# Narrower working widths in the Gram elimination loop (VectorE and TensorE) and in the GpSimd sign recursion

A Trainium2 kernel in raw Bass, reviewed for correctness before it was run.

## The reference

~~~python
import numpy as np
import jax
import jax.numpy as jnp
def _softmax(x, axis=-1):
    return jax.nn.softmax(x, axis=axis)
def _gelu(x):
    return jax.nn.gelu(x, approximate=True)
def _silu(x):
    return jax.nn.silu(x)
def _sigmoid(x):
    return jax.nn.sigmoid(x)
def _layernorm(x, axis=-1, eps=1e-05):
    m = jnp.mean(x, axis=axis, keepdims=True)
    v = jnp.var(x, axis=axis, keepdims=True)
    return (x - m) / jnp.sqrt(v + eps)
def _scatter_add(tgt, idx, src, axis=0):
    return tgt.at[idx].add(src)
def _segment_sum(src, seg, n):
    return jax.ops.segment_sum(src, seg, n)
kernel_name = 'mk_cond_seq_d2_seqx_r8_bf2983'
def setup_inputs(seed: int=0):
    np.random.seed(seed)
    _w = jnp.asarray
    def _rec_inputs():
        import jax
        import jax.numpy as jnp
        _rk = jax.random.key(seed)
        x = 1.648e-05 + 1 * jax.random.normal(jax.random.fold_in(_rk, 1), (8, 256, 144), jnp.float32)
        _lenS = 256 - jax.random.randint(jax.random.fold_in(_rk, 7), (8,), 0, max(1, 256 // 4) + 1, jnp.int32)
        _lenS2 = 256 - jax.random.randint(jax.random.fold_in(_rk, 8), (8,), 0, max(1, 256 // 4) + 1, jnp.int32)
        cond_1152 = 0.00914911 + 1.00357 * jax.random.normal(jax.random.fold_in(_rk, 11), (8, 144), jnp.float32)
        return (x, cond_1152)
    x, cond_1152 = _rec_inputs()
    def _L0_cond_setup():
        import jax, jax.numpy as jnp
        import numpy as np
        B, L, C = (8, 128, 144)
        H = 16
        D = C // H
        FF = int(C * 4.0)
        EPS = 1e-06
        def _layernorm(x):
            mu = jnp.mean(x, axis=-1, keepdims=True)
            var = jnp.mean(jnp.square(x - mu), axis=-1, keepdims=True)
            return (x - mu) * jax.lax.rsqrt(var + EPS)
        def _modulate(x, shift, scale):
            return x * (1.0 + scale) + shift
        def _attention(h, W_qkv, b_qkv, W_proj, b_proj):
            b, l, c = h.shape
            qkv = h @ W_qkv + b_qkv
            qkv = qkv.reshape(b, l, 3, H, D)
            q, k, v = (qkv[:, :, 0], qkv[:, :, 1], qkv[:, :, 2])
            scale = D ** (-0.5)
            scores = jnp.einsum('blhd,bmhd->bhlm', q * scale, k)
            attn = jax.nn.softmax(scores, axis=-1)
            o = jnp.einsum('bhlm,bmhd->blhd', attn, v).reshape(b, l, c)
            return o @ W_proj + b_proj
        key = jax.random.key(seed)
        ks = jax.random.split(key, 12)
        s = 0.02
        return {'x': jax.random.normal(ks[0], (B, L, C), jnp.float32), 'c': jax.random.normal(ks[1], (B, 1, C), jnp.float32), 'W_qkv': jax.random.normal(ks[2], (C, 3 * C), jnp.float32) * s, 'b_qkv': jnp.zeros((3 * C,), jnp.float32), 'W_proj': jax.random.normal(ks[3], (C, C), jnp.float32) * s, 'b_proj': jnp.zeros((C,), jnp.float32), 'W_fc1': jax.random.normal(ks[4], (C, FF), jnp.float32) * s, 'b_fc1': jnp.zeros((FF,), jnp.float32), 'W_fc2': jax.random.normal(ks[5], (FF, C), jnp.float32) * s, 'b_fc2': jnp.zeros((C,), jnp.float32), 'W_ada': jax.random.normal(ks[6], (C, 6 * C), jnp.float32) * s, 'b_ada': jnp.zeros((6 * C,), jnp.float32)}
    _L0_cond_all = _L0_cond_setup()
    _L0_cond_in = {k: v for k, v in _L0_cond_all.items() if k in ('W_qkv', 'b_qkv', 'W_proj', 'b_proj', 'W_fc1', 'b_fc1', 'W_fc2', 'b_fc2', 'W_ada', 'b_ada')}
    del _L0_cond_all
    def _L1_cond_setup():
        import jax, jax.numpy as jnp
        import numpy as np
        from jax.scipy.linalg import expm
        N, D, COND_DIM = (144, 64, 144)
        B, T = (16, 128)
        def _rotation(cond, W, b):
            v = jax.nn.silu(cond) @ W.T + b
            iu, ju = jnp.triu_indices(D, k=1)
            A = jnp.zeros((cond.shape[0], D, D), dtype=v.dtype)
            A = A.at[:, iu, ju].set(v).at[:, ju, iu].set(-v)
            return expm(A)
        key = jax.random.key(seed)
        k1, k2, k3, k4, k5 = jax.random.split(key, 5)
        x = jax.random.normal(k1, (B, T, N), dtype=jnp.float32)
        cond = jax.random.normal(k2, (B, COND_DIM), dtype=jnp.float32)
        P = jax.random.normal(k3, (N, D), dtype=jnp.float32)
        n_skew = D * (D - 1) // 2
        bound = 1.0 / np.sqrt(COND_DIM)
        W = jax.random.uniform(k4, (n_skew, COND_DIM), minval=-bound, maxval=bound, dtype=jnp.float32)
        b = jax.random.uniform(k5, (n_skew,), minval=-bound, maxval=bound, dtype=jnp.float32)
        return {'x': x, 'cond': cond, 'P': P, 'W': W, 'b': b}
    _L1_cond_all = _L1_cond_setup()
    _L1_cond_in = {k: v for k, v in _L1_cond_all.items() if k in ('P', 'W', 'b')}
    del _L1_cond_all
    return {'x': x, 'cond_1152': cond_1152, 'L0_cond_W_qkv': _L0_cond_in['W_qkv'], 'L0_cond_b_qkv': _L0_cond_in['b_qkv'], 'L0_cond_W_proj': _L0_cond_in['W_proj'], 'L0_cond_b_proj': _L0_cond_in['b_proj'], 'L0_cond_W_fc1': _L0_cond_in['W_fc1'], 'L0_cond_b_fc1': _L0_cond_in['b_fc1'], 'L0_cond_W_fc2': _L0_cond_in['W_fc2'], 'L0_cond_b_fc2': _L0_cond_in['b_fc2'], 'L0_cond_W_ada': _L0_cond_in['W_ada'], 'L0_cond_b_ada': _L0_cond_in['b_ada'], 'L1_cond_P': _L1_cond_in['P'], 'L1_cond_W': _L1_cond_in['W'], 'L1_cond_b': _L1_cond_in['b']}
def reference(x, cond_1152, L0_cond_W_qkv, L0_cond_b_qkv, L0_cond_W_proj, L0_cond_b_proj, L0_cond_W_fc1, L0_cond_b_fc1, L0_cond_W_fc2, L0_cond_b_fc2, L0_cond_W_ada, L0_cond_b_ada, L1_cond_P, L1_cond_W, L1_cond_b):
    import jax
    import jax.numpy as jnp
    def _L0_cond_ref(x, c, W_qkv, b_qkv, W_proj, b_proj, W_fc1, b_fc1, W_fc2, b_fc2, W_ada, b_ada):
        import jax, jax.numpy as jnp
        import numpy as np
        B, L, C = (8, 128, 144)
        H = 16
        D = C // H
        FF = int(C * 4.0)
        EPS = 1e-06
        def _layernorm(x):
            mu = jnp.mean(x, axis=-1, keepdims=True)
            var = jnp.mean(jnp.square(x - mu), axis=-1, keepdims=True)
            return (x - mu) * jax.lax.rsqrt(var + EPS)
        def _modulate(x, shift, scale):
            return x * (1.0 + scale) + shift
        def _attention(h, W_qkv, b_qkv, W_proj, b_proj):
            b, l, c = h.shape
            qkv = h @ W_qkv + b_qkv
            qkv = qkv.reshape(b, l, 3, H, D)
            q, k, v = (qkv[:, :, 0], qkv[:, :, 1], qkv[:, :, 2])
            scale = D ** (-0.5)
            scores = jnp.einsum('blhd,bmhd->bhlm', q * scale, k)
            attn = jax.nn.softmax(scores, axis=-1)
            o = jnp.einsum('bhlm,bmhd->blhd', attn, v).reshape(b, l, c)
            return o @ W_proj + b_proj
        ada = jax.nn.silu(c) @ W_ada + b_ada
        shift_msa, scale_msa, gate_msa, shift_mlp, scale_mlp, gate_mlp = jnp.split(ada, 6, axis=-1)
        h = _modulate(_layernorm(x), shift_msa, scale_msa)
        x = x + gate_msa * _attention(h, W_qkv, b_qkv, W_proj, b_proj)
        h = _modulate(_layernorm(x), shift_mlp, scale_mlp)
        mlp = jax.nn.gelu(h @ W_fc1 + b_fc1, approximate=True) @ W_fc2 + b_fc2
        x = x + gate_mlp * mlp
        return x
    def _L1_cond_ref(x, cond, P, W, b):
        import jax, jax.numpy as jnp
        import numpy as np
        from jax.scipy.linalg import expm
        N, D, COND_DIM = (144, 64, 144)
        B, T = (16, 128)
        def _rotation(cond, W, b):
            v = jax.nn.silu(cond) @ W.T + b
            iu, ju = jnp.triu_indices(D, k=1)
            A = jnp.zeros((cond.shape[0], D, D), dtype=v.dtype)
            A = A.at[:, iu, ju].set(v).at[:, ju, iu].set(-v)
            return expm(A)
        U, _ = jnp.linalg.qr(P)
        R = _rotation(cond, W, b)
        z = jnp.einsum('btn,nd->btd', x, U)
        z_rot = jnp.einsum('btd,bde->bte', z, R)
        x_rot = x + jnp.einsum('btd,nd->btn', z_rot - z, U)
        return x_rot
    x = _L0_cond_ref(x, cond_1152[:, None, :], L0_cond_W_qkv, L0_cond_b_qkv, L0_cond_W_proj, L0_cond_b_proj, L0_cond_W_fc1, L0_cond_b_fc1, L0_cond_W_fc2, L0_cond_b_fc2, L0_cond_W_ada, L0_cond_b_ada)
    x = _L1_cond_ref(x, cond_1152, L1_cond_P, L1_cond_W, L1_cond_b)
    return x
_drawn_inputs = setup_inputs
def setup_inputs(seed=0):
    import zlib
    import numpy as np
    out = dict(_drawn_inputs(seed))
    spreads = {'L0_cond_b_qkv': (0.0, 0.8),
     'L0_cond_b_proj': (0.0, 0.503),
     'L0_cond_b_fc1': (0.0, 0.8),
     'L0_cond_b_fc2': (0.0, 0.49),
     'L0_cond_b_ada': (0.0, 0.503)}
    factors = {'L0_cond_W_qkv': 8.0,
     'L0_cond_W_proj': 8.0,
     'L0_cond_W_fc1': 5.329,
     'L0_cond_W_fc2': 4.932,
     'L0_cond_W_ada': 2.719}
    for name, (base, spread) in spreads.items():
        noise = np.random.default_rng([zlib.crc32(name.encode()), seed]).standard_normal(out[name].shape)
        drawn = base * np.exp(spread * noise) if base else spread * noise
        out[name] = jnp.asarray(drawn.astype(out[name].dtype))
    for name, factor in factors.items():
        out[name] = (out[name] * factor).astype(out[name].dtype)
    return out
~~~

## The kernel before

This version passed the check below.

Parts that the change does not touch are left out, as marked.

~~~python
from contextlib import ExitStack
import concourse.bass as bass
from concourse import mybir
F32 = mybir.dt.float32
BF16 = mybir.dt.bfloat16
ACT = mybir.ActivationFunctionType
ALU = mybir.AluOpType
AX = mybir.AxisListType
def cond_seq_program(nc, x, cond, w_qkv, b_qkv, w_proj, b_proj, w_fc1, b_fc1, w_fc2, b_fc2,
                     w_ada, b_ada, p_mat, w_rot, b_rot, out):
    B, L, C = x.shape
    H = 16
    D = C // H
    FF = w_fc1.shape[1]
    R = p_mat.shape[1]
    NV = w_rot.shape[0]
    LT = L // 128
    NT = B * LT
    CB = C - 128
    QC = 96
    NQ = 2 * C // QC
    FC = FF // 128
    FL = FF - 128 * FC
    G = H // 4
    SR = 6 * CB + 3
    KS = 96
    ATT_SCALE = float(D) ** -0.5
    ATT_EPS = 1e-6
    SQUARINGS = 14
    BP = B // 2
    VR = 16
    VP = NV // VR
    Q_RUNS = [(0, 0, 1, 3), (3, 1, 1, 2), (5, 2, 1, 1)]
    K_RUNS = [(5, 0, 1, 1), (3, 0, 2, 1), (0, 0, 3, 1)]
    ctx = ExitStack()
    with ctx:
        def sb(name, shape, dt=F32):
            return ctx.enter_context(nc.sbuf_tensor(name, shape, dt))
        def pb(name, shape, dt=F32):
            return ctx.enter_context(nc.psum_tensor(name, shape, dt))
        def sem(name):
            return ctx.enter_context(nc.semaphore(name))
        scr_ada = nc.dram_tensor("scr_ada", [B, 6 * C], F32, kind="Internal").ap()
        scr_v = nc.dram_tensor("scr_v", [B, NV], F32, kind="Internal").ap()
        scr_qk = nc.dram_tensor("scr_qk", [3, 2 * C, L], BF16, kind="Internal").ap()
# ... lines 46 to 154 left out
        S = {}
# ... lines 156 to 159 left out
        A_STAGES = {"X": 0, "P": 0, "S": 0, "M": 1, "F": 2, "N": 2}
        A_USES = {6: [("sq00", "S"), ("hT", "N"), ("sq01", "S"), ("qk01", "F"), ("nmT", "M"), ("tt0", "P"), ("oc", "P")],
                  7: [("oT0", "X"), ("oT1", "X"), ("oT2", "X"), ("oT3", "X"), ("qk2", "F"), ("tt1", "P"), ("proj", "P")]}
        A_FIRST, A_LAST = -2, B - 1
        B_STAGES = {"R": -2, "D": 0, "U": 1, "N": 2}
        B_USES = {6: [("x2T", "R"), ("w", "R"), ("hT", "N")], 7: [("z", "R"), ("fc2", "D")]}
        B_FIRST, B_LAST = -2, B + 1
        class Shared:
# ... lines 168 to 171 left out
            def at(self, name, b):
                bank, i, offset = self.where[name]
                return bank, (b - offset - self.first) * self.n[bank] + self.base[bank] + i
            def claim(self, pe, name, b):
                bank, k = self.at(name, b)
                if not (isinstance(k, int) and k == 0):
                    pe.wait_ge(s(f"bank{bank}_drained"), k)
                return misc[bank]
            def filled(self, ins, name):
                ins.then_inc(s(f"bank{self.where[name][0]}_filled"), 1)
            def skip(self, pe, name, b):
                self.claim(pe, name, b)
                pe.sem_inc(s(f"bank{self.where[name][0]}_filled"), 1)
                pe.sem_inc(s(f"bank{self.where[name][0]}_drained"), 1)
            def await_fill(self, eng, name, b):
                bank, k = self.at(name, b)
                eng.wait_ge(s(f"bank{bank}_filled"), k + 1)
                return misc[bank]
            def drained(self, ins, name):
                ins.then_inc(s(f"bank{self.where[name][0]}_drained"), 1)
            def await_drain(self, eng, name, b):
                bank, k = self.at(name, b)
                eng.wait_ge(s(f"bank{bank}_drained"), k + 1)
        def settled(eng, name):
            eng.sem_inc(s(f"{name}_passed"), 1)
        UA = Shared(A_STAGES, A_USES, A_FIRST, {6: 0, 7: 0})
        UB = Shared(B_STAGES, B_USES, B_FIRST, {bank: (A_LAST - A_FIRST + 1) * len(names) for bank, names in A_USES.items()})
        def real(b):
            return not isinstance(b, int) or 0 <= b < B
        def squares(t):
            return not isinstance(t, int) or 0 <= t < SQUARINGS // 2
        def later(b):
            return not isinstance(b, int) or b > 0
        def run(eng, first, last, lo, hi, turn):
            for t in range(first, lo):
                turn(t, t % 2)
            with eng.Fori(0, (hi - lo) // 2) as i:
                for u in range(2):
                    turn(i * 2 + (lo + u), (lo + u) % 2)
            for t in range(hi, last + 1):
                turn(t, t % 2)
        UNROLLED = 4
        def eliminations(eng, step, between, last=8):
            for k in range(8 * UNROLLED):
                step(k // 8, k % 8)
                for work in between.get(k, ()):
                    work()
            with eng.Fori(0, R // 8 - 1 - UNROLLED) as i:
                for u in range(8):
                    step(i + UNROLLED, u)
            for u in range(last):
                step(R // 8 - 1, u)
        A_TURNS = (A_FIRST, A_LAST, 1, 5)
        B_TURNS = (B_FIRST, B_LAST, 2, 6)
        block = ctx.enter_context(nc.Block())
        values_psum = pst[0][:, 0:2, :].rearrange("p a l -> p (a l)")[:, 0:LT * C]
        def blocks(bank):
            return bank[:, 0:2, :].rearrange("p a (b n) -> p (a b) n", n=2 * R)
        ROTATED = [(0, 3, pst[1][0:R, 0:2, :].rearrange("p a l -> p (a l)")),
                   (3, 3, pst[1][0:R, 2:4, :].rearrange("p a l -> p (a l)")),
                   (6, B - 6, ps[1][0:R, :])]
        @block.sync
        def _(sp):
            sp.sem_inc(s("out_written"), 32)
            sp.dma_start(pa[:, :], p_mat[0:128, :]).then_inc(s("p_loaded"), 16)
            sp.dma_start(pbm[:, :], p_mat[128:C, :]).then_inc(s("p_loaded"), 16)
            sp.dma_start(csb[:, :], cond).then_inc(s("cond_loaded"), 16)
# ... lines 239 to 321 left out
            def turn_b(t, par):
                if real(t + 2):
                    modulation(t + 2, par, 3 * C, t + 2 + B)
                if real(t - 2):
# ... lines 326 to 329 left out
                    settled(sp, "sp")
                    sp.dma_start(out[bass.ds(b, 1)].rearrange("a (t p) c -> p (a t) c", p=128), osb[:, par, :, :]).then_inc(s("out_written"), 16)
            modulation(0, 0, 0, 0)
            run(sp, *A_TURNS, turn_a)
# ... lines 334 to 336 left out
        def _(pool):
            def zero_then_select(t, view, pattern, base, fill, name):
                nc.gpsimd.memset(t, 0.0).then_inc(s(name), 1)
                pool.wait_ge(s(name), 1)
                nc.gpsimd.affine_select(out=view, in_=view, compare_op=ALU.not_equal, fill=fill, base=base,
                                        pattern=pattern, channel_multiplier=1).then_inc(s(name), 1)
            zero_then_select(ident[:, :], ident[:, :], [[-1, 128]], 0, 1.0, "ident_ready")
            nc.gpsimd.memset(silu[:, C:C + 1], 1.0).then_inc(s("ones_ready"), 1)
            nc.gpsimd.memset(up[:, :, :], 0.0).then_inc(s("up_zeroed"), 1)
            nc.gpsimd.memset(ub[:, :, :], 0.0).then_inc(s("ub_zeroed"), 1)
            zero_then_select(gm[:, :], gm[:, R + 1:2 * R + 1], [[-1, R]], 0, 1.0, "gm_ready")
            for i in range(2):
                zero_then_select(ew[:, i, :], ew[:, i, :], [[-1, R]], -1, 1.0, f"ew{i}_ready")
                pool.wait_ge(s(f"ew{i}_ready"), 2)
                nc.gpsimd.memset(ew[0:1, i, R - 1:R], 1.0).then_inc(s(f"ew{i}_ready"), 1)
            nc.gpsimd.memset(sgn[:, :], -1.0).then_inc(s("signs_set_up"), 1)
            nc.gpsimd.memset(q1[:, :, R:R + 1], 0.0).then_inc(s("signs_set_up"), 1)
            zero_then_select(half_i[:, :, :], half_i[:, :, :], [[0, BP], [-1, 2 * R]], 0, 0.5, "half_ready")
            nc.gpsimd.memset(hr[:, :, 6 * CB:SR], 1.0).then_inc(s("h_one"), 1)
            nc.gpsimd.memset(otok[:, :, C:C + 1], 1.0).then_inc(s("h_one"), 1)
            nc.gpsimd.memset(qs[:, :, :, :], 0.0).then_inc(s("stacks_zeroed"), 1)
            nc.gpsimd.memset(ks[0:KS, :, :, :], 0.0).then_inc(s("stacks_zeroed"), 1)
            pool.wait_ge(s("stacks_zeroed"), 2)
            nc.gpsimd.memset(ks[KS:128, :, :, :], 1.0).then_inc(s("stacks_zeroed"), 1)
            pool.wait_ge(s("stacks_zeroed"), 3)
            nc.gpsimd.memset(ve[:, :, :, :, :], 0.0).then_inc(s("ve_zeroed"), 1)
            pool.wait_ge(s("ve_zeroed"), 1)
            nc.gpsimd.memset(ve[:, :, :, :, D:D + 1], 1.0).then_inc(s("ve_zeroed"), 1)
            pool.wait_ge(s("ident_ready"), 2)
            nc.gpsimd.tensor_copy(identb[:, :], ident[:, :]).then_inc(s("identb_ready"), 1)
            def by_channel(src, dst):
                for k in range(2):
                    nc.gpsimd.tensor_copy(dst[:, C * k:C * k + C].rearrange("p (d h) -> p d h", h=H),
                                          src[:, C * k:C * k + C].rearrange("p (h d) -> p d h", d=D)).then_inc(s("wqk_ready"), 1)
            pool.wait_ge(s("wqkv_loaded"), 48)
            pool.wait_ge(s("mlp_loaded"), 96)
            for n, (w, at, width) in enumerate(((wqkv_b, 0, 3 * C), (wfc1_b, 3 * C, FF))):
                cols = slice(at, at + width)
                nc.gpsimd.tensor_copy(wpart[:, 0, cols], w[:, :]).then_inc(s("wpart_ready"), 1)
                pool.wait_ge(s("wpart_ready"), 2 * n + 1)
                nc.gpsimd.tensor_tensor(wrest[:, cols], w[:, :], wpart[:, 0, cols], ALU.subtract).then_inc(s("wpart_ready"), 1)
            pool.wait_ge(s("wpart_ready"), 4)
            nc.gpsimd.tensor_copy(wpart[:, 1, :], wrest[:, :]).then_inc(s("wpart_ready"), 1)
            pool.wait_ge(s("wpart_ready"), 5)
            nc.gpsimd.tensor_tensor(wpart[:, 2, :], wrest[:, :], wpart[:, 1, :], ALU.subtract).then_inc(s("wpart_ready"), 1)
            by_channel(wqkv_a, wqk_a)
            pool.wait_ge(s("signs_set_up"), 2)
            pool.wait_ge(s("q_ready"), 2)
            with pool.Fori(0, R // 8) as i:
                for u in range(8):
                    done = i * 72 + 9 * u
                    def finished(ins):
                        ins.then_inc(s("sign_step"), 1)
                    def then(ins, k, fixed=False):
                        finished(ins)
                        pool.wait_ge(s("sign_step"), done + k)
                        if fixed:
                            settled(pool, "sign_step")
                    old, new = q1[:, u % 2, :], q1[:, 1 - u % 2, 0:R]
                    col = bass.ds(i * 8 + u, 1)
                    then(nc.gpsimd.tensor_tensor(q1m[:, :], old, ident[0:R, col].to_broadcast([R, R + 1]), ALU.mult), 1, True)
                    then(nc.gpsimd.partition_all_reduce(q1r[:, :], q1m[:, :], R, bass.bass_isa.ReduceOp.add), 2, True)
                    then(nc.gpsimd.tensor_scalar(sgn[:, 1:2], q1r[:, 0:1], 0.0, 0.5, ALU.is_lt, ALU.subtract), 3, True)
                    then(nc.gpsimd.tensor_tensor(pm[:, col], sgn[:, 1:2], q1r[:, 0:1], ALU.subtract), 4, True)
                    finished(nc.gpsimd.tensor_tensor(sgn[:, 2:3], pm[:, col], pm[:, col], ALU.mult))
                    nc.gpsimd.tensor_tensor(sgn[:, 3:4], old[:, 0:1], pm[:, col], ALU.mult).then_inc(s("sign_column"), 1)
                    pool.wait_ge(s("sign_step"), done + 5)
                    finished(nc.gpsimd.tensor_tensor(sgn[:, 4:5], sgn[:, 2:3], sgn[:, 0:1], ALU.pow))
                    pool.wait_ge(s("sign_step"), done + 6)
                    pool.wait_ge(s("sign_column"), i * 8 + u + 1)
                    then(nc.gpsimd.tensor_tensor(sgn[:, 5:6], sgn[:, 3:4], sgn[:, 4:5], ALU.mult), 7)
                    then(nc.gpsimd.tensor_tensor(q1u[:, :], q1r[:, 1:R + 1], sgn[:, 5:6].to_broadcast([R, R]), ALU.mult), 8)
                    then(nc.gpsimd.tensor_tensor(new, old[:, 1:R + 1], q1u[:, :], ALU.add), 9)
        @block.scalar
        def _(act):
            act.sem_inc(s("exp_done"), 2)
            act.wait_ge(s("cond_loaded"), 16)
            nc.scalar.activation(cexp[:, :], csb[:, :], ACT.Exp, scale=-1.0).then_inc(s("cexp_ready"), 1)
            def siluT():
                act.wait_ge(s("siluT_filled"), 1)
                nc.scalar.copy(siluT_a[:, :], ps[0][:, 0:B]).then_inc(s("siluT_ready"), 1)
                nc.scalar.copy(siluT_b[:, :], ps[0][0:CB + 1, B:2 * B]).then_inc(s("siluT_ready"), 1)
            def conditioning():
                act.wait_ge(s("ada_filled"), 1)
                for i in range(4):
                    n = 6 * C // 4
                    nc.scalar.copy(ada[:, n * i:n * i + n], ps[1][32 * i:32 * i + B, 0:n]).then_inc(s("ada_copied"), 1)
            def wrT(i, a):
                def copy():
                    name, dst, bank, k = ("wrTa", wrT_a, misc[6 + i % 2], 128) if a else ("wrTb", wrT_b, ps[i % 2], CB)
                    act.wait_ge(s(f"{name}_filled"), i + 1)
                    nc.scalar.copy(dst[0:k, :].rearrange("k (p r) -> k r p", r=VR)[:, 4 * i:4 * i + 4, :],
                                   bank[0:k, 0:4 * VP].rearrange("k (r p) -> k r p", p=VP)).then_inc(s(f"{name}_ready"), 1)
                return copy
            def v_quarter(i):
                def copy():
                    act.wait_ge(s("v_filled"), 1)
                    nc.scalar.copy(vsb[:, 504 * i:504 * i + 504], m6[32 * i:32 * i + B, 0:504]).then_inc(s("v_ready"), 1)
                return copy
            def ln_root():
                act.wait_ge(s("lnv_ready"), 1)
                nc.scalar.activation(lns[:, :], lnv[:, :], ACT.Sqrt).then_inc(s("lns_ready"), 1)
            def eliminated(i, u):
                act.wait_ge(s("inv_filled"), i * 8 + u + 1)
                nc.scalar.copy(gm[:, R + 1:2 * R + 1], pst[1][0:R, 0, 0:R]).then_inc(s("inv_step"), 1)
            act.wait_ge(s("gm_ready"), 2)
            act.sem_inc(s("inv_step"), 1)
# ... lines 444 to 449 left out
            def evac_hT(u, b, slot):
                m = u.await_fill(act, "hT", b)
                if u is UA and (not isinstance(b, int) or b >= 2):
                    act.wait_ge(s("values_filled"), b - 1)
                if u is UB and (not isinstance(b, int) or b >= 2):
                    act.wait_ge(s("fc1_filled"), b - 1)
                nc.scalar.copy(hTa[:, slot, :], m[:, 0:L])
# ... lines 457 to 518 left out
            def turn_b(t, par):
# ... lines 520 to 525 left out
                if real(t + 1):
                    b = t + 1
                    act.wait_ge(s("fc1_filled"), b + 1)
                    slot = (par + 1) % 2
                    if not isinstance(b, int) or b >= 2:
                        UB.await_drain(act, "fc2", b - 2)
                    nc.scalar.activation(gT[:, slot, 0:FC, :], pst[slot][:, :, :], ACT.Gelu_apprx_tanh)
# ... lines 533 to 537 left out
        def _(dve):
            steps = [0]
            def then(ins, name="dve_step"):
                steps[0] += 1
                ins.then_inc(s("dve_step"), 1)
                dve.wait_ge(s("dve_step"), steps[0])
            dve.sem_inc(s("max_done"), 2)
            def silu_of_cond():
                dve.wait_ge(s("cexp_ready"), 1)
                then(nc.vector.tensor_scalar(cden[:, :], cexp[:, :], 1.0, None, ALU.add))
                then(nc.vector.reciprocal(crec[:, :], cden[:, :]))
                nc.vector.tensor_tensor(silu[:, 0:C], csb[:, :], crec[:, :], ALU.mult).then_inc(s("silu_ready"), 1)
            def conditioning():
                dve.wait_ge(s("ada_copied"), 4)
                for i in (1, 4):
                    nc.vector.tensor_scalar(ada[:, C * i:C * i + C], ada[:, C * i:C * i + C], 1.0, None, ALU.add).then_inc(s("ada_ready"), 1)
            def tile_statistics(tiles):
                for t in tiles:
                    nc.vector.bn_stats(bst[:, t, :], xin[:, t, :]).then_inc(s("bn_done"), 1)
            def tile_aggregates(tiles, done):
                dve.wait_ge(s("bn_done"), done)
                for t in tiles:
                    nc.vector.bn_aggr(mv[:, t, :], bst[:, t, :]).then_inc(s("bn_done"), 1)
            def variance(n):
                dve.wait_ge(s("bn_done"), 2 * NT * n)
                nc.vector.tensor_scalar(lnv[:, :], mv[:, :, 1], ATT_EPS, None, ALU.add).then_inc(s("lnv_ready"), 1)
            def deviation(n):
                dve.wait_ge(s("lns_ready"), n)
                then(nc.vector.reciprocal(lnr[:, :], lns[:, :]))
                then(nc.vector.tensor_tensor(lnt[:, :], lnr[:, :], lnr[:, :], ALU.mult))
                then(nc.vector.tensor_tensor(lnu[:, :], lnt[:, :], lnv[:, :], ALU.mult))
                then(nc.vector.tensor_scalar(lnt[:, :], lnu[:, :], -0.5, 1.5, ALU.mult, ALU.add))
                then(nc.vector.tensor_tensor(rstd[:, :], lnt[:, :], lnr[:, :], ALU.mult))
            dve.wait_ge(s("gm_ready"), 2)
            dve.wait_ge(s("gram_filled"), 1)
            then(nc.vector.tensor_copy(gm[:, 0:R], pst[0][0:R, 0, 0:R]))
            nc.vector.tensor_copy(pT[:, :], pst[1][0:R, 0, 0:C]).then_inc(s("pT_ready"), 1)
            for i in range(2):
                dve.wait_ge(s(f"ew{i}_ready"), 3)
            then(nc.vector.reciprocal(rp[:, :], gm[0:1, 0:1]))
            nc.vector.tensor_scalar(ew[0:1, 0, 0:R - 1], gm[0:1, 1:R], rp[0:1, 0:1], -1.0, ALU.mult, ALU.mult).then_inc(s("ew_set"), 1)
            state = pst[0][0:R, 0, 1:R + 1]
            def eliminated(i, u):
                dve.wait_ge(s("elim_filled"), i * 8 + u + 1)
                nc.vector.reciprocal(rp[:, :], state[0:1, 0:1]).then_inc(s("pivot"), 1)
                nc.vector.tensor_copy(gm[:, 0:R], state)
                dve.wait_ge(s("pivot"), i * 8 + u + 1)
                nc.vector.tensor_scalar(ew[0:1, (u + 1) % 2, 0:R - 1], state[0:1, 1:R], rp[0:1, 0:1], -1.0,
                                        ALU.mult, ALU.mult).then_inc(s("ew_set"), 1)
            def loaded_statistics(i):
                def work():
                    if i == 0:
                        dve.wait_ge(s("x_loaded"), 32)
                    tile_statistics(range(2 * i, 2 * i + 2))
                return work
            between = {0: [silu_of_cond], 6: [conditioning], 27: [lambda: variance(1)], 29: [lambda: deviation(1)]}
            between |= {15 + i: [loaded_statistics(i)] for i in range(8)}
            between |= {23 + i: [lambda i=i: tile_aggregates(range(4 * i, 4 * i + 4), NT)] for i in range(4)}
            eliminations(dve, eliminated, between, last=7)
            dve.wait_ge(s("linvT_filled"), 1)
            nc.vector.tensor_copy(linvT[:, :], pst[1][0:R, 0, 0:R]).then_inc(s("linvT_ready"), 1)
            dve.wait_ge(s("qtu_filled"), 1)
            then(nc.vector.tensor_copy(qtu[:, :], pst[0][0:R, 0, 0:C]))
            then(nc.vector.tensor_tensor(qsq[:, :], qtu[:, :], qtu[:, :], ALU.mult))
            nc.vector.tensor_reduce(qn[:, 0:1], qsq[:, :], AX.X, ALU.add).then_inc(s("qn_ready"), 1)
            dve.wait_ge(s("qn_root"), 1)
            then(nc.vector.reciprocal(qn[:, 2:3], qn[:, 1:2]))
            then(nc.vector.tensor_tensor(qn[:, 3:4], qn[:, 2:3], qn[:, 2:3], ALU.mult))
            then(nc.vector.tensor_tensor(qn[:, 4:5], qn[:, 3:4], qn[:, 0:1], ALU.mult))
            then(nc.vector.tensor_scalar(qn[:, 5:6], qn[:, 4:5], -0.5, 1.5, ALU.mult, ALU.add))
            then(nc.vector.tensor_tensor(qn[:, 6:7], qn[:, 5:6], qn[:, 2:3], ALU.mult))
            nc.vector.tensor_scalar(qt[:, :], qtu[:, :], qn[:, 6:7], None, ALU.mult).then_inc(s("qt_ready"), 1)
            dve.wait_ge(s("q_filled"), 1)
            then(nc.vector.tensor_copy(qa[:, :], pst[1][:, 0, 0:R]))
            nc.vector.tensor_copy(qb[:, :], pst[1][0:CB, 0, R:2 * R]).then_inc(s("q_ready"), 1)
            nc.vector.tensor_scalar(q1[:, 0, 0:R], qa[0:R, :], 0.5, None, ALU.mult).then_inc(s("q_ready"), 1)
            def scaled_matrix():
                dve.wait_ge(s("up_loaded"), 16 * (R - 1))
# ... lines 616 to 619 left out
                dve.wait_ge(s("upT_filled"), 1)
                then(nc.vector.tensor_tensor(q0[:, :, :], ub[:, :, :], blocks(pst[0]), ALU.subtract))
                for i in range(2):
                    nc.vector.tensor_scalar(aa[:, :, i, :], q0[:, :, :], (-1.0) ** i * 2.0 ** -SQUARINGS, None, ALU.mult).then_inc(s("aa_ready"), 1)
            def polynomial():
# ... lines 625 to 627 left out
                then(nc.vector.tensor_copy(a2[:, :, :], blocks(pst[1])))
                then(nc.vector.scalar_tensor_tensor(out=q0[:, :, :], in0=a2[:, :, :], scalar=1.0 / 24, in1=half_i[:, :, :], op0=ALU.mult, op1=ALU.add))
                for i in range(2):
                    nc.vector.scalar_tensor_tensor(out=qq[:, :, i, :], in0=aa[:, :, i, :], scalar=1.0 / 6, in1=q0[:, :, :],
                                                   op0=ALU.mult, op1=ALU.add).then_inc(s("qq_ready"), 1)
            def exponential_of_scaled():
                dve.wait_ge(s("e0_filled"), 1)
                nc.vector.tensor_tensor(ef[:, :, :, :].rearrange("p b e n -> p (b e n)"), pst[0][:, :, :].rearrange("p a l -> p (a l)"),
                                        aa[:, :, :, :].rearrange("p b e n -> p (b e n)"), ALU.add).then_inc(s("ef_ready"), 1)
            def squared(level, i, t):
                if not squares(t):
                    return
                if level == 0:
                    m = UA.await_fill(dve, f"sq0{i}", t)
# ... lines 642 to 648 left out
                else:
                    ins.then_inc(s(f"sq1{i}_drained"), 1)
            def rotated_basis():
                dve.wait_ge(s("sign_step"), 9 * R)
                for i in range(2):
                    dve.wait_ge(s(f"sq1{i}_drained"), SQUARINGS // 2)
# ... lines 655 to 669 left out
            def modulate(n, slot, u, b):
# ... lines 671 to 674 left out
                if later(b):
                    u.await_drain(dve, "hT", b - 1)
                nc.vector.tensor_tensor(h[:, :, :], hs[:, :, :], wide(ms[:, slot, 0:C]), ALU.add).then_inc(s("h_step"), 1)
                rem = h[:, :, 128:C]
                def stacked(first, count):
# ... lines 680 to 684 left out
                dve.wait_ge(s("h_step"), n * 5 + 2)
                nc.vector.tensor_tensor(hrest[:, :, 0, :], rem, hr[:, :, 0:CB], ALU.subtract).then_inc(s("h_step"), 1)
                dve.wait_ge(s("h_step"), n * 5 + 3)
                nc.vector.tensor_copy(stacked(3, 2), repeated(hrest[:, :, 0, :], 2)).then_inc(s("h_step"), 1)
                dve.wait_ge(s("h_step"), n * 5 + 4)
                nc.vector.tensor_tensor(hr[:, :, 5 * CB:6 * CB], hrest[:, :, 0, :], hr[:, :, 3 * CB:4 * CB], ALU.subtract).then_inc(s("h_step"), 1)
            def normalise(b, n):
                if later(n):
                    dve.wait_ge(s("scaled"), n)
                for t in range(LT):
                    i = b * LT + t
                    ins = nc.vector.tensor_scalar(hb[:, t, :], xin[:, bass.ds(i, 1), :].rearrange("p a c -> p (a c)"),
                                                  mv[:, bass.ds(i, 1), 0], rstd[:, bass.ds(i, 1)],
                                                  ALU.subtract, ALU.mult)
                ins.then_inc(s("normed"), 1)
            def gated(m, b, which):
                return nc.vector.tensor_tensor(res[:, :, :], m[:, 0:LT * C].rearrange("p (t c) -> p t c", t=LT),
                                               gates[:, which, bass.ds(b, 1), :].to_broadcast([128, LT, C]), ALU.mult)
            def turn_a(t, par):
                def maxima(us):
                    for u in us:
                        if real(t + 1):
                            k, lt = u // 2, u % 2
                            dve.wait_ge(s("max_filled"), (t + 1) * 16 + u + 1)
                            nc.vector.tensor_reduce(nm[:, lt, 2 * k:2 * k + 2], ps[u % 2][:, :].rearrange("p (h l) -> p h l", h=2),
                                                    AX.X, ALU.max, negate=True).then_inc(s("max_done"), 1)
                if isinstance(t, int) and t == A_LAST:
                    dve.wait_ge(s("x1_ready"), B)
# ... lines 713 to 721 left out
                if real(t + 1):
# ... lines 723 to 725 left out
                    dve.wait_ge(s("shift_high"), b + 1)
                    nc.vector.tensor_tensor(nmb[:, :, 1, :], nm[:, :, :], nmb[:, :, 0, :], ALU.subtract).then_inc(s("shift_ready"), 1)
                squared(1, 0, t)
                if real(t):
# ... lines 730 to 738 left out
                if real(t + 2):
                    b = t + 2
                    UA.await_drain(dve, "qk2", b)
                    nc.vector.tensor_tensor(qkr[:, :, :], qk32[:, :, :], parts[:, 0, :, :], ALU.subtract).then_inc(s("rest_ready"), 1)
                    dve.wait_ge(s("rest_ready"), b + 1)
                    if later(b):
# ... lines 745 to 747 left out
                    if later(b):
                        dve.wait_ge(s("part2_written"), b * 16)
                    nc.vector.tensor_tensor(parts[:, 2, :, :], qkr[:, :, :], parts[:, 1, :, :], ALU.subtract).then_inc(s("low_ready"), 1)
                squared(1, 1, t)
                if real(t):
# ... lines 753 to 756 left out
                    xb = xin[:, bass.ds(t * LT, LT), :]
                    nc.vector.tensor_tensor(xb, xb, res[:, :, :], ALU.add).then_inc(s("x1_ready"), 1)
                if isinstance(t, int) and t == -2:
                    scaled_matrix()
# ... lines 761 to 773 left out
            def turn_b(t, par):
# ... lines 775 to 777 left out
                if real(t - 2):
# ... lines 779 to 781 left out
                    nc.vector.tensor_tensor(osb[:, par, :, :], m[:, 0:LT * C].rearrange("p (t c) -> p t c", t=LT),
                                            x2c[:, par, :, :], ALU.add).then_inc(s("out_ready"), 1)
                    dve.wait_ge(s("out_ready"), b + 1)
                    dve.sem_inc(s("bank6_drained"), 1)
                if real(t):
                    m = UB.await_fill(dve, "fc2", t)
                    UB.drained(gated(m, t, 1), "fc2")
                    UB.await_drain(dve, "fc2", t)
                    nc.vector.tensor_tensor(x2c[:, par, :, :], xin[:, bass.ds(t * LT, LT), :], res[:, :, :], ALU.add).then_inc(s("x2_ready"), 1)
                if isinstance(t, int) and t == 1:
                    rotated_basis()
            run(dve, *B_TURNS, turn_b)
        @block.tensor
        def _(pe):
            mm = nc.tensor.matmul
            tr = nc.tensor.transpose
            pe.wait_ge(s("ident_ready"), 2)
            pe.wait_ge(s("p_loaded"), 32)
            tr(pst[1][0:R, 0, 0:128], pa[:, :], ident[:, :])
            tr(pst[1][0:R, 0, 128:C], pbm[:, :], ident[0:CB, 0:CB])
            mm(pst[0][0:R, 0, 0:R], pa[:, :], pa[:, :], start=True, stop=False)
            mm(pst[0][0:R, 0, 0:R], pbm[:, :], pbm[:, :], start=False, stop=True).then_inc(s("gram_filled"), 1)
            pe.wait_ge(s("pT_ready"), 1)
            def siluT():
                pe.wait_ge(s("ones_ready"), 1)
                pe.wait_ge(s("silu_ready"), 1)
                tr(ps[0][:, 0:B], silu[:, 0:128], ident[0:B, 0:B])
                tr(ps[0][0:CB + 1, B:2 * B], silu[:, 128:C + 1], ident[0:B, 0:B]).then_inc(s("siluT_filled"), 1)
            def quarters(bank, weights, n, part):
                a, w = (siluT_a, siluT_b)[part], weights[part]
                for i in range(4):
                    last = mm(bank[32 * i:32 * i + B, 0:n], a[:, :], w[:, n * i:n * i + n], start=(part == 0), stop=(part == 1))
                return last
            def conditioning(part):
                if part == 0:
# ... lines 817 to 820 left out
                    last.then_inc(s("ada_filled"), 1)
            def wrT(i, a):
                def transposes():
                    if i == 0:
                        pe.wait_ge(s("wr_loaded"), 32)
                        pe.wait_ge(s("ada_copied"), 4)
                    if i >= 2:
                        pe.wait_ge(s("wrTa_ready" if a else "wrTb_ready"), i - 1)
                    bank, lo, hi = (misc[6 + i % 2], 0, 128) if a else (ps[i % 2], 128, C)
                    for r in range(4):
                        last = tr(bank[0:hi - lo, VP * r:VP * r + VP], wr[:, 4 * i + r, lo:hi], ident[0:VP, 0:VP])
                    last.then_inc(s("wrTa_filled" if a else "wrTb_filled"), 1)
                return transposes
            def entries(part):
                if part == 0:
                    pe.wait_ge(s("wrTa_ready"), 4)
                    pe.wait_ge(s("wrTb_ready"), 4)
                last = quarters(m6, (wrT_a, wrT_b), NV // 4, part)
                if part == 1:
                    last.then_inc(s("v_filled"), 1)
            def eliminate(i, u):
                k = i * 8 + u
                pe.wait_ge(s("ew_set"), k + 1)
                settled(pe, "pe")
                mm(pst[0][0:R, 0, 0:R + 1], ew[:, u % 2, :], gm[:, 0:R + 1], start=True, stop=True).then_inc(s("elim_filled"), 1)
                pe.wait_ge(s("inv_step"), k + 1)
                settled(pe, "pe")
                mm(pst[1][0:R, 0, 0:R], ew[:, u % 2, :], gm[:, R + 1:2 * R + 1], start=True, stop=True).then_inc(s("inv_filled"), 1)
            between = {1: [siluT]}
            between |= {3 + i: [lambda i=i: conditioning(i)] for i in range(2)}
            between |= {7 + 2 * i + (1 - a): [wrT(i, a)] for i in range(4) for a in range(2)}
            between |= {16 + i: [lambda i=i: entries(i)] for i in range(2)}
            eliminations(pe, eliminate, between)
            pe.wait_ge(s("inv_step"), R + 1)
            tr(pst[1][0:R, 0, 0:R], gm[:, R + 1:2 * R + 1], ident[0:R, 0:R]).then_inc(s("linvT_filled"), 1)
            pe.wait_ge(s("linvT_ready"), 1)
            mm(pst[0][0:R, 0, 0:C], linvT[:, :], pT[:, :], start=True, stop=True).then_inc(s("qtu_filled"), 1)
            pe.wait_ge(s("qt_ready"), 1)
            tr(pst[1][:, 0, 0:R], qt[0:R, 0:128], ident[0:R, 0:R])
            tr(pst[1][0:CB, 0, R:2 * R], qt[0:R, 128:C], ident[0:R, 0:R]).then_inc(s("q_filled"), 1)
            def transpose_upper():
                pe.wait_ge(s("values_used"), 1)
                pe.wait_ge(s("ub_ready"), 2)
                for p in range(BP):
                    last = tr(blocks(pst[0])[:, p, :], ub[:, p, :], ident[:, :])
                last.then_inc(s("upT_filled"), 1)
            def square_matrix():
                pe.wait_ge(s("aa_ready"), 2)
                for p in range(BP):
                    last = mm(blocks(pst[1])[:, p, :], aa[:, p, 1, :], aa[:, p, 0, :], start=True, stop=True)
                last.then_inc(s("a2_filled"), 1)
            def times_square():
# ... lines 873 to 875 left out
                for p in range(BP):
                    for e in range(2):
                        last = mm(o[:, p, e, :], a2[:, p, :], qq[:, p, e, :], start=True, stop=True)
                last.then_inc(s("e0_filled"), 1)
            def rotate_basis():
                pe.wait_ge(s("efs_ready"), 2)
                for b0, n, bank in ROTATED:
                    for b in range(b0, b0 + n):
                        last = mm(bank[:, C * (b - b0):C * (b - b0) + C], efs[:, b, :], qt[:, :], start=True, stop=True)
                    last.then_inc(s("fq_filled"), 1)
                pe.wait_ge(s("fq_ready"), len(ROTATED))
            def two_chunks(m, src):
                for lt in range(LT):
                    tr(m[:, 128 * lt:128 * lt + 128], src[:, lt, 0:128], ident[:, :])
                    k = src.shape[2] - 128
                    last = tr(m[0:k, L + 128 * lt:L + 128 * lt + 128], src[:, lt, 128:128 + k], ident[:, :])
                return last
            def project(o, a, b, wa, wb):
                mm(o, a, wa, start=True, stop=False)
                return mm(o, b, wb, start=False, stop=True)
            def transpose_h(u, b, n):
                pe.wait_ge(s("h_step"), n * 5 + 5)
# ... lines 898 to 1114 left out
_INS = ['x', 'cond_1152', 'L0_cond_W_qkv', 'L0_cond_b_qkv', 'L0_cond_W_proj', 'L0_cond_b_proj', 'L0_cond_W_fc1',
        'L0_cond_b_fc1', 'L0_cond_W_fc2', 'L0_cond_b_fc2', 'L0_cond_W_ada', 'L0_cond_b_ada', 'L1_cond_P',
        'L1_cond_W', 'L1_cond_b']
_OUTS = [((8, 256, 144), 'float32')]
def kernel(**inputs):
# ... lines 1120 to 1125 left out
    for name in _INS:
        a = _np.ascontiguousarray(inputs[name])
        arrays[f"in_{name}_dram"] = a
        args.append(nc.dram_tensor(f"in_{name}_dram", a.shape, _mybir.dt.from_np(a.dtype), kind="ExternalInput").ap())
    for i, (shape, dtype) in enumerate(_OUTS):
        dt = _mybir.dt.from_np(_np.dtype(dtype))
        args.append(nc.dram_tensor(f"out_{i}_dram", shape, dt, kind="ExternalOutput").ap())
# ... lines 1133 to 1136 left out
~~~

## The change

Both recursions shift their active matrix one column to the left per step, so the trailing columns become dead as the steps proceed. The change trims the work to the live width. The elimination uses `left(i)` columns, which is R less 8 per finished block and fixed at 32 inside the dynamic loop. The sign recursion is split into four loops of 16 steps with widths 64, 48, 32 and 16. Step order, semaphores and double buffering stay the same, and only operand widths shrink.

~~~diff
--- before.py
+++ after.py
@@ -210,8 +210,10 @@
                     turn(i * 2 + (lo + u), (lo + u) % 2)
             for t in range(hi, last + 1):
                 turn(t, t % 2)
         UNROLLED = 4
+        def left(i):
+            return R - 8 * (i if isinstance(i, int) else UNROLLED)
         def eliminations(eng, step, between, last=8):
             for k in range(8 * UNROLLED):
                 step(k // 8, k % 8)
                 for work in between.get(k, ()):
@@ -381,33 +383,36 @@
             nc.gpsimd.tensor_tensor(wpart[:, 2, :], wrest[:, :], wpart[:, 1, :], ALU.subtract).then_inc(s("wpart_ready"), 1)
             by_channel(wqkv_a, wqk_a)
             pool.wait_ge(s("signs_set_up"), 2)
             pool.wait_ge(s("q_ready"), 2)
-            with pool.Fori(0, R // 8) as i:
-                for u in range(8):
-                    done = i * 72 + 9 * u
-                    def finished(ins):
-                        ins.then_inc(s("sign_step"), 1)
-                    def then(ins, k, fixed=False):
-                        finished(ins)
-                        pool.wait_ge(s("sign_step"), done + k)
-                        if fixed:
-                            settled(pool, "sign_step")
-                    old, new = q1[:, u % 2, :], q1[:, 1 - u % 2, 0:R]
-                    col = bass.ds(i * 8 + u, 1)
-                    then(nc.gpsimd.tensor_tensor(q1m[:, :], old, ident[0:R, col].to_broadcast([R, R + 1]), ALU.mult), 1, True)
-                    then(nc.gpsimd.partition_all_reduce(q1r[:, :], q1m[:, :], R, bass.bass_isa.ReduceOp.add), 2, True)
-                    then(nc.gpsimd.tensor_scalar(sgn[:, 1:2], q1r[:, 0:1], 0.0, 0.5, ALU.is_lt, ALU.subtract), 3, True)
-                    then(nc.gpsimd.tensor_tensor(pm[:, col], sgn[:, 1:2], q1r[:, 0:1], ALU.subtract), 4, True)
-                    finished(nc.gpsimd.tensor_tensor(sgn[:, 2:3], pm[:, col], pm[:, col], ALU.mult))
-                    nc.gpsimd.tensor_tensor(sgn[:, 3:4], old[:, 0:1], pm[:, col], ALU.mult).then_inc(s("sign_column"), 1)
-                    pool.wait_ge(s("sign_step"), done + 5)
-                    finished(nc.gpsimd.tensor_tensor(sgn[:, 4:5], sgn[:, 2:3], sgn[:, 0:1], ALU.pow))
-                    pool.wait_ge(s("sign_step"), done + 6)
-                    pool.wait_ge(s("sign_column"), i * 8 + u + 1)
-                    then(nc.gpsimd.tensor_tensor(sgn[:, 5:6], sgn[:, 3:4], sgn[:, 4:5], ALU.mult), 7)
-                    then(nc.gpsimd.tensor_tensor(q1u[:, :], q1r[:, 1:R + 1], sgn[:, 5:6].to_broadcast([R, R]), ALU.mult), 8)
-                    then(nc.gpsimd.tensor_tensor(new, old[:, 1:R + 1], q1u[:, :], ALU.add), 9)
+            def sign(k, u, W):
+                done = k * 9
+                def finished(ins):
+                    ins.then_inc(s("sign_step"), 1)
+                def then(ins, k, fixed=False):
+                    finished(ins)
+                    pool.wait_ge(s("sign_step"), done + k)
+                    if fixed:
+                        settled(pool, "sign_step")
+                old, new = q1[:, u % 2, 0:W + 1], q1[:, 1 - u % 2, 0:W]
+                col = bass.ds(k, 1)
+                then(nc.gpsimd.tensor_tensor(q1m[:, 0:W + 1], old, ident[0:R, col].to_broadcast([R, W + 1]), ALU.mult), 1, True)
+                then(nc.gpsimd.partition_all_reduce(q1r[:, 0:W + 1], q1m[:, 0:W + 1], R, bass.bass_isa.ReduceOp.add), 2, True)
+                then(nc.gpsimd.tensor_scalar(sgn[:, 1:2], q1r[:, 0:1], 0.0, 0.5, ALU.is_lt, ALU.subtract), 3, True)
+                then(nc.gpsimd.tensor_tensor(pm[:, col], sgn[:, 1:2], q1r[:, 0:1], ALU.subtract), 4, True)
+                finished(nc.gpsimd.tensor_tensor(sgn[:, 2:3], pm[:, col], pm[:, col], ALU.mult))
+                nc.gpsimd.tensor_tensor(sgn[:, 3:4], old[:, 0:1], pm[:, col], ALU.mult).then_inc(s("sign_column"), 1)
+                pool.wait_ge(s("sign_step"), done + 5)
+                finished(nc.gpsimd.tensor_tensor(sgn[:, 4:5], sgn[:, 2:3], sgn[:, 0:1], ALU.pow))
+                pool.wait_ge(s("sign_step"), done + 6)
+                pool.wait_ge(s("sign_column"), k + 1)
+                then(nc.gpsimd.tensor_tensor(sgn[:, 5:6], sgn[:, 3:4], sgn[:, 4:5], ALU.mult), 7)
+                then(nc.gpsimd.tensor_tensor(q1u[:, 0:W], q1r[:, 1:W + 1], sgn[:, 5:6].to_broadcast([R, W]), ALU.mult), 8)
+                then(nc.gpsimd.tensor_tensor(new, old[:, 1:W + 1], q1u[:, 0:W], ALU.add), 9)
+            for quarter in range(4):
+                with pool.Fori(0, R // 32) as i:
+                    for u in range(8):
+                        sign(i * 8 + (R // 4 * quarter + u), u, R - R // 4 * quarter)
         @block.scalar
         def _(act):
             act.sem_inc(s("exp_done"), 2)
             act.wait_ge(s("cond_loaded"), 16)
@@ -579,11 +584,11 @@
             state = pst[0][0:R, 0, 1:R + 1]
             def eliminated(i, u):
                 dve.wait_ge(s("elim_filled"), i * 8 + u + 1)
                 nc.vector.reciprocal(rp[:, :], state[0:1, 0:1]).then_inc(s("pivot"), 1)
-                nc.vector.tensor_copy(gm[:, 0:R], state)
+                nc.vector.tensor_copy(gm[:, 0:left(i)], state[:, 0:left(i)])
                 dve.wait_ge(s("pivot"), i * 8 + u + 1)
-                nc.vector.tensor_scalar(ew[0:1, (u + 1) % 2, 0:R - 1], state[0:1, 1:R], rp[0:1, 0:1], -1.0,
+                nc.vector.tensor_scalar(ew[0:1, (u + 1) % 2, 0:left(i) - 1], state[0:1, 1:left(i)], rp[0:1, 0:1], -1.0,
                                         ALU.mult, ALU.mult).then_inc(s("ew_set"), 1)
             def loaded_statistics(i):
                 def work():
                     if i == 0:
@@ -841,9 +846,9 @@
             def eliminate(i, u):
                 k = i * 8 + u
                 pe.wait_ge(s("ew_set"), k + 1)
                 settled(pe, "pe")
-                mm(pst[0][0:R, 0, 0:R + 1], ew[:, u % 2, :], gm[:, 0:R + 1], start=True, stop=True).then_inc(s("elim_filled"), 1)
+                mm(pst[0][0:R, 0, 0:left(i) + 1], ew[:, u % 2, :], gm[:, 0:left(i) + 1], start=True, stop=True).then_inc(s("elim_filled"), 1)
                 pe.wait_ge(s("inv_step"), k + 1)
                 settled(pe, "pe")
                 mm(pst[1][0:R, 0, 0:R], ew[:, u % 2, :], gm[:, R + 1:2 * R + 1], start=True, stop=True).then_inc(s("inv_filled"), 1)
             between = {1: [siluT]}
~~~

## The check

The check is the build for the chip, then a run in the instruction-level simulator with its race detector on. The run must end, and the outputs must be finite and agree with the reference within bounds. The ways it can end:

A. it passes
B. a data race: two accesses to the same memory (SBUF, PSUM or DRAM) that nothing orders, a PSUM bank conflict among them
C. a semaphore race: a wait that different increments can meet, or an increment or clear that is not ordered with a wait and can change what the wait sees
D. deadlock or hang: instructions wait on each other for ever, whether the build finds the cycle, the simulator stops, or the run times out
E. NaN or inf turns up in an output or on the way
F. wrong values: finite, but they differ from the reference by more than the check allows
G. a read of memory that was never written or still holds another tile's data, or an access out of bounds
H. the build refuses the kernel: no space, an operand or instruction that the hardware rules do not allow, or a check of the builder such as low-precision accumulation
I. the chip stops the program with an error

## The review, before the run

Here R = 64. The Trainium skill's "TensorE: Matmul & The Clock Gate" says that a matmul computes `lhsT.T @ rhs`. One step therefore gives out[j] = gm[j+1] + ew[0,j]·gm[0] for j < 63, and out[63] = gm[0]. State is read one column to the right. Before step m, columns 0..63-m of the state are live and the rest are zero. Rows 64-m..63 hold finished pivot rows, with pivot i at row 64-m+i.

**Matmul width, `gm[:, 0:left(i) + 1]`.** Safe.
- At i=1, `left` is 56 and column 56 is read. It was zeroed by the full-width copy at k=7 and is not written again.
- The same holds at 48, 40, 32 and 8. Inside the Fori, `i + UNROLLED` is not an int, so `left` is 32 for steps 32..55. At step 32 exactly 32 columns are live.
- VectorE reads PSUM columns 1..left, and this matmul wrote all of them.

**Multiplier row, `ew[0:1, (u + 1) % 2, 0:left(i) - 1]`.** This place deserves the least trust.
- The full-width write used to clear the tail of the row on every trip. The trimmed write clears only columns below left-1, and there are two buffers.
- The row for step m is nonzero for j ≤ 62-m.
- `eliminated(0, 6)` prepares m=7 in buffer 1 and leaves a nonzero at j=55.
- The next write to buffer 1 is `eliminated(1, 0)`, with `left` = 56, which covers j=0..54. Column 55 keeps -M7[0,56]/M7[0,0], and no later write reaches it.
- Buffer 0 is clean: its m=8 row ends at j=54.
- The same leftover appears in buffer 1 at columns 47, 39, 31 and 7, from m=15, 23, 31 and 55.

**Does the leftover matter?** In the Gram half it lands on finished rows, which are not used again. The inverse half uses the same weights over all rows: `mm(pst[1][0:R, 0, 0:R], ew[:, u % 2, :], gm[:, R + 1:2 * R + 1], ...)`.
- At m=9, out[55] should be gm[56], which is finished row 1 of L⁻¹. It receives c·row 9 as well.
- At m=11, row 3 receives c·row 11. This goes on up to row 55 receiving row 63.
- Every odd row up to 55 is contaminated, and low odd rows several times.
- P is 144×64 normal, so c is about 1/√(144-m), near 0.09.
- `linvT`, `qtu` and `qt` inherit this. The later scaling by `qn` only normalises each row and cannot restore orthogonality. Half the basis vectors are then wrong by roughly 10%, and the recovered signs may change too. The output term (z_rot - z)Uᵀ moves by several percent. All values stay finite.

**Sign recursion.** Safe.
- k = 8i + 16·quarter + u covers 0..63 once. `done = k * 9` matches the old `i * 72 + 9 * u`, the total is still 9R, and `sign_column` is still k+1. The inner `then` shadows k only as its own parameter.
- A leftover exists here too: buffer 1, column 48, written at k=14. At k=17 it enters column 47 after 18 steps, while live columns end at 45. It moves left at the same rate as the live edge. Columns do not mix, so it does not reach column 0 within 64 steps.

**Ordering.** Unchanged.
- VectorE overwrites `gm` and the other `ew` buffer only after `elim_filled`. TensorE waits for `ew_set` k+1 and `inv_step` k+1.
- `ew_set` still totals 64: one initial increment plus 63.
- No new tensors or banks are used, and every trimmed operand is a unit-step slice or a broadcast of an initialised buffer.

**Build.** Slices of `q1m` and `q1r` into `partition_all_reduce` keep R partitions. Odd matmul widths were already used (65).

Chances: A 6%, B 2%, C 1%, D 1%, E 1%, F 86%, G 1%, H 2%, I 0%.

Forecast: F.

## The result

The version gave wrong values.

~~~text
output 0 (8, 256, 144): relative error 4.785e-01 (under 2e-2 is asked for); farthest at (2, 49, 19): 3.8311753273010254 for -5.271235466003418
~~~

## The repair

A later version passed the same check. Against the failing version:

~~~diff
--- before.py
+++ after.py
@@ -206,19 +206,19 @@
             for t in range(first, lo):
                 turn(t, t % 2)
             with eng.Fori(0, (hi - lo) // 2) as i:
                 for u in range(2):
                     turn(i * 2 + (lo + u), (lo + u) % 2)
             for t in range(hi, last + 1):
                 turn(t, t % 2)
         UNROLLED = 4
         def left(i):
-            return R - 8 * (i if isinstance(i, int) else UNROLLED)
+            return min(R, R - 8 * (i if isinstance(i, int) else UNROLLED) + 1)
         def eliminations(eng, step, between, last=8):
             for k in range(8 * UNROLLED):
                 step(k // 8, k % 8)
                 for work in between.get(k, ()):
                     work()
             with eng.Fori(0, R // 8 - 1 - UNROLLED) as i:
                 for u in range(8):
                     step(i + UNROLLED, u)
             for u in range(last):
~~~

## Why

The fault is the trimmed write of the multiplier row in `eliminated`: `nc.vector.tensor_scalar(ew[0:1, (u + 1) % 2, 0:left(i) - 1], state[0:1, 1:left(i)], ...)`, with `left(i)` equal to `R - 8 * i` outside the dynamic loop and fixed at 32 inside it.

Before the change, each step rewrote columns 0 to 62 of that row. The dead part of `state` is zero, so the write did two jobs: it set the live multipliers, and it cleared what the same `ew` buffer held from two steps earlier. The trimmed write keeps the first job but misses one column of the second.

Let k = 8i + u, so the row prepared at k serves step m = k + 1 and is nonzero only for j ≤ 62 - m. The buffer was last written at k - 2, where the live part ended at j = 63 - k. At u = 0 of a block where `left` drops, k = 8i, so the old row ends at column 63 - 8i. The new write ends at `left(i) - 2` = 62 - 8i, one column short.

- The first case is `eliminated(0, 6)`, which leaves a multiplier in buffer 1 at column 55. `eliminated(1, 0)` writes only columns 0 to 54, and no later write reaches column 55.
- Columns 47, 39, 31 and 7 of buffer 1 keep leftovers in the same way.
- Buffer 0 stays clean. At u = 1 the old row ends at 62 - 8i, which the new write covers.

The row is used as weights by two matmuls. In the Gram half the leftover lands only on finished rows, which never become pivots again. In the inverse half, `mm(pst[1][0:R, 0, 0:R], ew[:, u % 2, :], gm[:, R + 1:2 * R + 1], ...)`, those rows are finished rows of the inverse factor, and they are the result. At m = 9, `out[55]` becomes row 1 plus c times row 9. At m = 11, row 3 receives c times row 11. The odd rows from 1 to 55 are spoiled, and the low ones several times.

`linvT`, `qtu` and `qt` inherit the error. Scaling each row by `qn` cannot restore orthogonality between rows. `qt` feeds both the sign recursion and the rotated basis, so every batch of the output can be wrong while all values stay finite. This fits the relative error of 4.785e-01.

The repair makes `left(i)` equal to `min(R, R - 8 * (i ...) + 1)`, which is 65 - 8i for i ≥ 1 outside the dynamic loop. The multiplier write then ends at 63 - 8i, exactly the last stale column, and the value it puts there comes from a dead column and is zero. In the dynamic loop `left` is 33, so column 31 is cleared on every trip. At i = 7 it is 9, so column 7 is cleared.

The matmul and the copy also widen by one. The matmul therefore freshly computes state column 64 - 8i, which the wider multiplier slice reads. The copy did not need the extra column. The `min` keeps i = 0 at 64; without it `gm[:, 0:left(i) + 1]` would take in the first column of the inverse half. This cures the cause and does not merely quiet the check.

The trimming of the sign recursion plays no part. The repair diff leaves its split widths unchanged, and that version passed.

The evidence does not settle how the error divides between the skewed basis itself and signs that came out flipped, because no intermediate value is shown.

## On a chip

A chip would give wrong results too: the stale multiplier is ordinary initialised data that an ordered matmul uses, so nothing depends on timing or on the checker. This rests on the code, with the Trainium skill's TensorE page for the product `lhsT.T @ rhs`; no chip run is shown.

## The review in hindsight

The forecast was right, and so was the cause. The deciding step was to ask what else the full-width write had done. The review noted that it "used to clear the tail of the row on every trip" and then compared the last live column of the row two steps back with the end of the new write, separately for each of the two buffers. That showed 55 against 54 at `eliminated(1, 0)`. Following the row into the inverse half then showed why the leftover is not harmless, although the Gram half tolerates it.

One estimate was too low. The review said the output term "moves by several percent", while the run shows a relative error of 4.785e-01. It had written that "the recovered signs may change too" but did not carry that into the size. "Half the basis vectors" is also slightly high: the odd rows from 1 to 55 are 28 of 64. Neither point affects the letter.

The sign recursion was cleared by a similar count of stale columns. The passing version, which keeps that code, agrees.

## What to carry to other kernels

When a change narrows a repeated write to the live width, check whether the old full-width write also cleared what an earlier step had left. With two alternating buffers, compare the end of the new write with the live end two steps back, at the first write to each buffer in each block where the width drops. Then follow every reader of the buffer: a leftover that is harmless in one matmul can spoil another that uses the same weights over all rows.
